# A change to a kernel

A Trainium2 kernel in raw Bass. Each change is traced through the code before it is run; then its result is given, and at the end why.

## The inputs

The reference program's inputs, by name, type and shape:

~~~text
x: float32 [8, 64, 64, 96]
L0_conv_in_proj_w: float32 [384, 96]
L0_conv_conv_w: float32 [192, 1, 3, 3]
L0_conv_conv_b: float32 [192]
L0_conv_x_proj_w: float32 [4, 38, 192]
L0_conv_dt_proj_w: float32 [4, 192, 6]
L0_conv_dt_proj_b: float32 [4, 192]
L0_conv_A_logs: float32 [768, 16]
L0_conv_Ds: float32 [768]
L0_conv_ln_g: float32 [192]
L0_conv_ln_b: float32 [192]
L0_conv_out_proj_w: float32 [96, 192]
L1_conv_W1: float32 [384, 96]
L1_conv_b1: float32 [384]
L1_conv_W2: float32 [96, 384]
L1_conv_b2: float32 [96]
L1_conv_coef: float32 [384, 3]
~~~

## The kernel

This version passes the check below. Parts that the changes do not touch are left out, as marked.

~~~python
from contextlib import ExitStack
import numpy as np
import concourse.bass as bass
from concourse import mybir
ALU = mybir.AluOpType
ACT = mybir.ActivationFunctionType
AX = mybir.AxisListType
F32 = mybir.dt.float32
F32R = mybir.dt.float32r
NB = 8
HW = 64
L = HW * HW
C = 96
# ... lines 14 to 18 left out
PADW = HW + 2
# ... lines 20 to 23 left out
HC2 = C // 2
def namer(nc, ctx, prefix):
    def sem(name):
        return ctx.enter_context(nc.semaphore(f"{prefix}_{name}"))
# ... lines 28 to 39 left out
def pre_phase(nc, ctx, T, S):
    sem = namer(nc, ctx, "pre")
# ... lines 42 to 47 left out
    xc = [T(f"xc{i}", [C, PADW, PADW]) for i in range(2)]
# ... lines 49 to 82 left out
    def gate_job(b, half, q, r):
        return NJOB * b + 8 + 6 * q + 2 + 2 * half + r
# ... lines 85 to 87 left out
    def sync(e):
        for t, n in ((win, "winT"), (cwr, "cwr"), (cb, "cb"), (cww, "cww"), (gmat, "gmat")):
            e.dma_start(t[:], S[n]).then_inc(weights_in, 16)
        def load(b):
            if b >= 2:
                e.wait_ge(split_made, b - 1)
            e.dma_start(xt[b % 2][:], S["xT"][b]).then_inc(x_in[b % 2], 16)
        def store(i, name, b, half, q):
            e.dma_start(S[name][b, half, :, q * 1024:(q + 1) * 1024], xs[:, i % NX, :]).then_inc(stored[i % NX], 16)
# ... lines 97 to 99 left out
        load(0)
        load(1)
        for b in range(NB):
            for q in range(4):
# ... lines 104 to 107 left out
                for half in range(2):
                    e.wait_ge(job_out, gate_job(b, half, q, 1) + 1)
                    store(gate_slot(b, half, q), "sz", b, half, q)
                if q == 1 and b + 2 < NB:
                    load(b + 2)
        store_wide(NB - 1, 3)
        for x in range(NX):
            e.wait_ge(stored[x], 16 * len(range(x, 16 * NB, NX)))
    def tensor(e):
# ... lines 117 to 119 left out
        def bank(job):
            if job >= NBANK:
                e.wait_ge(job_out, job - NBANK + 1)
            return ps[job % NBANK][0:C, :]
        def project(b, job, col, h0):
            o = bank(job)
            split_product(e, o, [w[:, col:col + C] for w in wins],
                          [x[:, h0 + 1:h0 + 9, 1:HW + 1] for x in xp[b % 2]]).then_inc(job_done)
        def conv(b, job, h0):
            o = bank(job)
            for t in range(9):
                i = split_product(e, o, [w[:, t, :] for w in wtap],
                                  [v[:, h0 + t // 3:h0 + t // 3 + 8, t % 3:t % 3 + HW] for v in xp[b % 2]], t == 0, t == 8)
# ... lines 133 to 136 left out
        for b in range(NB):
            e.wait_ge(split_made, b + 1)
            for r in range(8):
                project(b, NJOB * b + r, C, r * 8)
            for q in range(4):
                for r in range(2):
                    conv(b, conv_job(b, q, r), q * 16 + r * 8)
                for half in range(2):
                    for r in range(2):
                        project(b, gate_job(b, half, q, r), ND + half * C, q * 16 + r * 8)
                if q == 0 and b + 1 < NB:
                    group(b + 1)
    def vector(e):
        def stats(b):
# ... lines 151 to 158 left out
            e.scalar_tensor_tensor(mv[:, 1:2], mv[:, 0:1], mv[:, 0:1], mv[:, 1:2], ALU.mult, ALU.add).then_inc(stat_step)
# ... lines 160 to 165 left out
        def wide(b, q):
            i = wide_slot(b, q)
            acc = xs[:, i % NX, :].rearrange("p (h w) -> p h w", w=HW)
# ... lines 169 to 171 left out
            for t in range(9):
                v = xc[b % 2][:, q * 16 + t // 3:q * 16 + t // 3 + 16, t % 3:t % 3 + HW]
                if t == 0:
                    e.tensor_scalar(acc, v, cww[:, 0:1], None, ALU.mult).then_inc(tap_done)
                else:
                    e.wait_ge(tap_done, n + t)
                    e.scalar_tensor_tensor(acc, v, cww[:, t:t + 1], acc, ALU.mult, ALU.add).then_inc(tap_done)
# ... lines 179 to 191 left out
        for b in range(NB):
            for q in range(4):
                wide(b, q)
                if q == 0 and b + 1 < NB:
                    stats(b + 1)
    def scalar(e):
# ... lines 198 to 214 left out
        for b in range(NB):
            for r in range(8):
# ... lines 217 to 220 left out
                e.copy(xc[b % 2][:, r * 8 + 1:r * 8 + 9, 1:HW + 1],
                       ps[job % NBANK][0:C, :].rearrange("p (h w) -> p h w", w=HW)).then_inc(job_out)
            for q in range(4):
# ... lines 224 to 232 left out
                for half in range(2):
                    i = gate_slot(b, half, q)
                    slot_free(e, i)
                    for r in range(2):
                        job = gate_job(b, half, q, r)
                        e.wait_ge(job_done, job + 1)
                        e.activation(xs[:, i % NX, r * 512:(r + 1) * 512], ps[job % NBANK][0:C, :], ACT.Silu).then_inc(job_out)
                if q == 0 and b + 1 < NB:
                    rstd(b + 1)
                if q == 1 and b + 1 < NB:
                    normalise(b + 1)
        wide_silu(NB - 1, 3)
    def pool(e):
        for t in (xp[0][0], xp[0][1], xc[0], xp[1][0], xp[1][1], xc[1]):
            a = t[:].bitcast(F32) if t.dtype == F32R else t[:]
            for v in (a[:, 0, :], a[:, PADW - 1, :], a[:, 1:HW + 1, 0:1], a[:, 1:HW + 1, HW + 1:PADW]):
                e.memset(v, 0.0).then_inc(pads_set)
        e.wait_ge(pads_set, 24)
        for b in range(NB):
            v = xt[b % 2][:].rearrange("p (h w) -> p h w", w=HW)
            hi, lo = (t[:, 1:HW + 1, 1:HW + 1] for t in xp[b % 2])
# ... lines 254 to 256 left out
            e.tensor_copy(hi, v).then_inc(hi_made)
            e.wait_ge(hi_made, b + 1)
            e.tensor_tensor(lo, v, hi, ALU.subtract).then_inc(split_made)
    run_block(nc, sync, tensor, vector, scalar, pool)
def scan_phase(nc, ctx, T, S):
    sem = namer(nc, ctx, "scan")
# ... lines 263 to 286 left out
    psum = S["psumall"]
# ... lines 288 to 295 left out
    steps = [(b, k, ci, half) for b in range(NB) for k in range(NK) for ci in range(NCH) for half in range(2)]
# ... lines 297 to 301 left out
    ve_set = sem("ve_set")
# ... lines 303 to 328 left out
    def view(k, h, t0, n):
        if k % 2 == 0:
            return u[:, h, t0:t0 + n]
        return u[:, h, :].rearrange("p (h w) -> p w h", w=HW)[:, t0 // HW:(t0 + n) // HW, :]
    def shaped(ap, k):
        return ap if k % 2 == 0 else ap.rearrange("p (w h) -> p w h", h=HW)
# ... lines 335 to 349 left out
    def cell(un):
        b, k, ci, half, m, g, j = place(un)
        return (half * NJ + j) * NG + g
# ... lines 353 to 361 left out
    order = [("x", 0), ("dt", 0), ("dt", 1)] + [("rep", 0, i) for i in range(5)]
# ... lines 363 to 372 left out
    def sync(e):
        for t, n in consts:
            e.dma_start(t, S[n]).then_inc(consts_in, 16)
        def load_u(b):
# ... lines 377 to 379 left out
            for h in range(2):
                e.dma_start(u[:, h, :], S["xa"][b, h]).then_inc(u_in, 16)
        def spread_out(m):
# ... lines 383 to 387 left out
            e.dma_start(S["dl"][m % 2], dl).then_inc(dl_out, 16)
            e.wait_ge(dlu_made, m + 1)
            e.dma_start(S["dlu"][m % 2], dlu[:]).then_inc(dlu_out, 16)
        def spread_in(m):
            e.wait_ge(dlu_out, 16 * (m + 1))
            for j in range(NJ):
# ... lines 394 to 396 left out
                e.dma_start(dur[:, slot(m, j), :],
                            S["dlu"][m % 2, 32 * j:32 * j + 32, :].unsqueeze(1).to_broadcast([32, 4, TC])).then_inc(
                                dur_in[slot(m, j)], 16)
            e.wait_ge(dl_out, 16 * (m + 1))
            for j in range(NJ):
                if m >= 2:
                    e.wait_ge(exp_done, unit_of(m - 2, GB, j) + 1)
                e.dma_start(dlr[:, slot(m, j), :],
                            S["dl"][m % 2, 32 * j:32 * j + 32, :].unsqueeze(1).to_broadcast([32, 4, TC])).then_inc(
                                dlr_in[slot(m, j)], 16)
        def store_y(m):
            b, k, ci, half = steps[m]
            t0 = t_of(k, ci)
            e.wait_ge(y_copied, m + 1)
            e.dma_start(S["yk"][b, k, half, :, t0:t0 + TC], yt[:]).then_inc(y_stored, 16)
# ... lines 412 to 432 left out
    def tensor(e):
        def project(c, sub):
            b, k, ci, _ = steps[2 * c]
# ... lines 436 to 445 left out
        def delta(m):
            b, k, ci, half = steps[m]
            e.wait_ge(*held["dt", m])
            e.wait_ge(sx_copied, m // 2 + 1)
            for sub in range(2):
                r = e.matmul(stage[0:C, sub * 512:(sub + 1) * 512], dtw[C:C + NR, k * ND + half * C:k * ND + (half + 1) * C],
# ... lines 452 to 482 left out
        e.wait_ge(ve_set, 3)
        project(0, 0)
        project(0, 1)
# ... lines 486 to 490 left out
        for un in range(NUNIT + 12):
# ... lines 492 to 496 left out
            if n % 2 == 0:
                if x < 3 and n and n < NSTEP:
                    rep(c - 1, x + 2)
                if x in (4, 7) and c < NCHUNK:
                    project(c, x // 7)
# ... lines 502 to 508 left out
    def vector(e):
# ... lines 510 to 512 left out
        def delta(m):
            b, k, ci, half = steps[m]
            kk = k * 2 + half
# ... lines 516 to 519 left out
            e.scalar_tensor_tensor(dl, stage[0:C, :], dtb[:, kk:kk + 1], dlu[:], ALU.add, ALU.max).then_inc(dl_made)
# ... lines 521 to 525 left out
        def scan(un):
            b, k, ci, half, m, g, j = place(un)
# ... lines 528 to 543 left out
            e.tensor_tensor_scan(H[:, un % NH, ::step], decay[:, ::step], drive[:, ::step], init,
                                 ALU.mult, ALU.add).then_inc(scan_done)
        e.wait_ge(consts_in, NCONST)
        e.tensor_copy(selb[:], selbf).then_inc(ve_set)
        e.memset(c20[:], 20.0).then_inc(ve_set)
        e.tensor_scalar(ndtb[:], dtb[:], -1.0, 20.0, ALU.mult, ALU.add).then_inc(ve_set)
# ... lines 550 to 565 left out
    def scalar(e):
        def project(c):
# ... lines 568 to 570 left out
            e.copy(dts, stage[C:C + NR, :])
            e.copy(sx[:, c % 2, :], stage[0:C, :]).then_inc(sx_copied)
        def delta(m):
            b, k, ci, half = steps[m]
            kk = k * 2 + half
# ... lines 576 to 583 left out
        def rep(c, i):
            e.wait_ge(rep_done, rep_index(c, i) + 1)
            if i < NG:
                if c:
                    e.wait_ge(hc_done, unit_of(2 * c - 1, i, NJ - 1) + 1)
                else:
                    e.wait_ge(ve_set, 1)
                e.copy(crep[:, i, :], stage).then_inc(rep_out)
            else:
                if c:
                    e.wait_ge(pool_mul_done, 3 * 2 * c)
                e.copy(brep[:], stage).then_inc(rep_out)
        def exp(un):
            if un >= NUNIT:
                return
            b, k, ci, half, m, g, j = place(un)
            ae = ((k * 2 + half) * NJ + j) * NG + g
# ... lines 601 to 610 left out
        def carry(un):
# ... lines 612 to 614 left out
            e.copy(car[:, cc:cc + 1], H[:, un % NH, last:last + 1]).then_inc(carried)
        def copy_y(m):
# ... lines 617 to 619 left out
            e.copy(yt[:], yps[0:C, :]).then_inc(y_copied)
# ... lines 621 to 625 left out
        e.wait_ge(ve_set, 3)
        project(0)
# ... lines 628 to 633 left out
        for un in range(NUNIT + 12):
# ... lines 635 to 639 left out
            if n % 2 == 0:
                if 1 <= x <= 3 and n and n < NSTEP:
                    rep(c - 1, x + 1)
                if x == 8 and c < NCHUNK:
                    project(c)
# ... lines 645 to 653 left out
    def pool(e):
        def delta(m):
            b, k, ci, half = steps[m]
            e.wait_ge(dl_made, m + 1)
            e.wait_ge(u_in, 32 * (b + 1))
            e.tensor_tensor(shaped(dlu[:], k), shaped(dl, k), view(k, half, t_of(k, ci), TC), ALU.mult).then_inc(dlu_made)
# ... lines 660 to 665 left out
        def weigh(un):
            b, k, ci, half, m, g, j = place(un)
# ... lines 668 to 689 left out
def post_phase(nc, ctx, T, S):
    sem = namer(nc, ctx, "post")
    jm = T("jm", [C, C])
# ... lines 693 to 715 stand in the diff
    xu = [T(f"xu{i}", [128, 2, 512], F32R) for i in range(2)]
    hs = T("hs", [128, 2, 3, 512])
    s12 = T("s12", [128, 2, 128])
    cm = T("cm", [128, 8])
    w1s = [T(f"w1s{i}", [128, 2, HID], F32R) for i in range(2)]
    w1f = T("w1f", [128, HID])
# ... lines 722 to 745 stand in the diff
    pool_added = sem("pool_added")
    meaned = sem("meaned")
    squared = sem("squared")
# ... lines 749 to 752 left out
    gated = sem("gated")
    projected = sem("projected")
    x_squared = sem("x_squared")
    reduced = sem("reduced")
# ... lines 757 to 762 left out
    side_ve = sem("side_bank_read_ve")
    side_ac = sem("side_bank_read_ac")
    up_done = sem("up_done")
# ... lines 766 to 770 left out
    down_w_done = sem("down_w_done")
    down_h_done = sem("down_h_done")
    main_ve = sem("main_bank_read_ve")
    main_ac = sem("main_bank_read_ac")
    banks = {}
    def number(jobs, first, count, tally):
        held = []
        for key, reader in jobs:
            tally[reader] = tally.get(reader, 0) + 1
            n = len(held)
            held.append((reader, tally[reader]))
# ... lines 782 to 787 stand in the diff
                    yield ("var", b, t - 1), side_ac
                if t < 8:
                    yield ("mean", b, t), side_ve
            for n in range(16):
                yield ("project", b, n), side_ve
            for n in range(3):
                yield ("stat", b, n), side_ve
    def main_jobs():
        for b in range(NB):
            for n in range(12):
                yield ("up", b, n), main_ac if n % 2 else main_ve
            for q in range(32 + BACKLAG):
                if q < 32:
                    yield ("wide", b, q), main_ve
                if q >= BACKLAG:
                    yield ("back", b, q - BACKLAG), main_ve
# ... lines 804 to 814 stand in the diff
        return banks[key][0]
    def count(key):
        return banks[key][2]
    def take(e, key):
        o, held, _ = banks[key]
        if held:
            e.wait_ge(*held)
        return o
    terms = [(h, k, part) for k in (2, 0, 1, 3) for part in range(4) for h in range(2)]
    def adder(n):
        h, k, _ = terms[n]
        return pool_added if h and k else ve_added
    add_count = {}
    tally = {}
    for b in range(NB):
        for n in range(len(terms)):
# ... lines 831 to 846 stand in the diff
        lo, hi = half(b)
# ... lines 848 to 900 stand in the diff
                        e.wait_ge(gated, 8 * b + t - 1)
                    for h in range(2):
                        e.dma_start(sz[:, t % 2, h, :], S["sz"][b, h, :, t * 512:(t + 1) * 512]).then_inc(z_in[t % 2], 16)
                yield
# ... lines 905 to 914 stand in the diff
    def tensor(e):
# ... lines 916 to 926 stand in the diff
                    q = t - 1
                    o = take(e, ("var", b, q))
                    e.wait_ge(squared, 8 * b + q + 1)
# ... lines 930 to 932 left out
                if t < 8:
                    o = take(e, ("mean", b, t))
                    e.wait_ge(ve_added, add_count[b, 30])
                    e.wait_ge(pool_added, add_count[b, 31])
# ... lines 937 to 940 left out
            yv = y[0:C, :, :].rearrange("p a (h w) -> p a w h", w=HW)
            e.wait_ge(gated, 8 * (b + 1))
            for n in range(16):
# ... lines 944 to 950 stand in the diff
                yield
            o = take(e, ("stat", b, 0))
            e.wait_ge(reduced, 4 * (b + 1))
            e.wait_ge(ve_set, 2)
            for i in range(2):
                r = e.matmul(o[:, i:i + 1], s12[lo:hi, i, :], one[lo:hi, 0:1], start=True, stop=True)
            r.then_inc(stat1)
            o = take(e, ("stat", b, 1))
            e.wait_ge(side_ve, count(("stat", b, 0)))
# ... lines 960 to 963 left out
            o = take(e, ("stat", b, 2))
# ... lines 965 to 969 left out
        def resample(b):
            p = b % 2
            lo, hi = half(b)
            e.wait_ge(side_ve, count(("project", b, 15)))
            for n in range(12):
# ... lines 975 to 981 stand in the diff
                if t < 32:
                    o = take(e, ("wide", b, t))
                    if t == 0:
                        e.wait_ge(main_ve, count(("up", b, 10)))
                        e.wait_ge(main_ac, count(("up", b, 11)))
                        e.wait_ge(pool_set, 2)
                    for i in range(4):
                        for at in (0, 64):
                            r = e.matmul(o[at:at + 64, i * 128:(i + 1) * 128], t1v[at:at + 64, :, 4 * t + i], ut[at:at + 64, :],
                                         start=True, stop=True)
                    r.then_inc(wide_done)
                if t >= BACKLAG:
# ... lines 994 to 1003 stand in the diff
                    q = t - UPLAG
                    for i in range(3):
                        o = take(e, ("hidden", b, q, i))
                        e.wait_ge(main_ve, count(("wide", b, q)))
                        e.wait_ge(cm_step, 7 * b + 5)
# ... lines 1009 to 1029 stand in the diff
        e.memset(eps[:], 1e-5).then_inc(ve_set)
# ... lines 1031 to 1048 stand in the diff
                        w = w.rearrange("p (w h) -> p w h", h=HW)
                    else:
                        v = y[0:C, h, part * 1024:(part + 1) * 1024]
                    e.wait_ge(term_in[ring(b, n)], term_count(b, n))
                    if n >= 2:
                        e.wait_ge(adder(n - 2), add_count[b, n - 2])
                    if k:
                        e.tensor_tensor(v, v, w, ALU.add).then_inc(ve_added)
                    else:
                        e.scalar_tensor_tensor(v, w, dsum[:, h:h + 1], v, ALU.mult, ALU.add).then_inc(ve_added)
                yield
            for t in range(10):
# ... lines 1061 to 1067 left out
                if t < 8:
                    e.wait_ge(meaned, 8 * b + t + 1)
                    for h in range(2):
                        v = y[0:C, h, t * 512:(t + 1) * 512]
                        r = e.tensor_tensor(v, v, bank(("mean", b, t))[0:C, :], ALU.subtract)
                    r.then_inc(side_ve)
# ... lines 1074 to 1082 stand in the diff
                yield
            e.wait_ge(side_ve, count(("project", b, 15)))
            e.wait_ge(pool_set, 2)
# ... lines 1086 to 1097 stand in the diff
            if b:
                e.wait_ge(stat3, b)
            e.tensor_copy(cm[:, 0:2], bank(("stat", b, 0))[:, 0:2]).then_inc(side_ve)
            e.wait_ge(stat2, b + 1)
            e.tensor_copy(cm[:, 2:4], bank(("stat", b, 1))[:, 0:2]).then_inc(side_ve)
            e.wait_ge(side_ve, count(("stat", b, 1)))
# ... lines 1104 to 1118 left out
            if b >= 2:
                e.wait_ge(main_ve, count(("hidden", b - 2, 31, 2)))
            e.tensor_tensor(b1p[:, p, :], bank(("stat", b, 2))[:, 0:3], b1[:], ALU.add).then_inc(side_ve)
            e.wait_ge(side_ve, count(("stat", b, 2)))
            e.tensor_tensor(b1a[:, p, :], b1p[:, p, :], co[:, :, 2], ALU.mult).then_inc(cm_step)
            e.wait_ge(cm_step, 7 * b + 6)
            e.tensor_tensor(b1a[:, p, :], b1a[:, p, :], co[:, :, 1], ALU.add).then_inc(cm_step)
            yield
        def resample(b):
            p = b % 2
            lo, hi = half(b)
            for n in range(12):
                if n % 2 == 0:
                    e.wait_ge(up_done, 12 * b + n + 1)
                    if b:
                        e.wait_ge(down_h_done, 12 * b)
                    e.tensor_copy(t1[:, n * 512:(n + 1) * 512], bank(("up", b, n))[:]).then_inc(main_ve)
                yield
            for t in range(32 + BACKLAG):
                if t < 32:
                    e.wait_ge(hi_made, 32 * b + t + 1)
                    e.tensor_tensor(xu[1][:, t % 2, :], bank(("wide", b, t))[:], xu[0][:, t % 2, :], ALU.subtract).then_inc(main_ve)
                if t >= BACKLAG:
# ... lines 1142 to 1153 stand in the diff
                        v = hs[:, q % 2, i, :]
                        e.wait_ge(lin_made, 96 * b + 3 * q + i + 1)
# ... lines 1156 to 1166 stand in the diff
        interleave(gather, resample)
    def scalar(e):
# ... lines 1169 to 1175 stand in the diff
                    q = t - 2
                    e.wait_ge(scaled, 8 * b + q + 1)
                    for h in range(2):
                        v = y[0:C, h, q * 512:(q + 1) * 512]
                        r = e.activation(v, v, ACT.Identity, bias=lnb[:, h:h + 1], scale=lng[:, h:h + 1])
                    r.then_inc(affine_made)
                if 1 <= t < 9:
                    q = t - 1
                    v = rs[:, q % 2, :]
                    e.wait_ge(var_summed, 8 * b + q + 1)
                    if 8 * b + q >= 2:
                        e.wait_ge(scaled, 8 * b + q - 1)
                    e.activation(v, bank(("var", b, q))[0:C, :], ACT.Ln, bias=eps[0:C, :]).then_inc(side_ac)
                    e.wait_ge(side_ac, count(("var", b, q)))
                    e.activation(v, v, ACT.Exp, scale=-0.5).then_inc(rstd_made)
                if t < 8:
                    e.wait_ge(side_ve, count(("mean", b, t)))
                    if 8 * b + t:
                        e.wait_ge(var_summed, 8 * b + t)
                    e.activation(sq[:], y[0:C, :, t * 512:(t + 1) * 512], ACT.Square).then_inc(squared)
                yield
            for _ in range(16):
                yield
# ... lines 1199 to 1205 stand in the diff
            yield
            e.wait_ge(cm_step, 7 * b + 1)
            e.activation(cm[:, 5:6], cm[:, 4:5], ACT.Ln, bias=eps[:], scale=-1.0).then_inc(cm_ln)
            e.wait_ge(cm_ln, b + 1)
            e.activation(cm[:, 6:7], cm[:, 5:6], ACT.Exp, scale=-0.5).then_inc(cm_rstd)
            yield
            yield
            yield
        def resample(b):
            p = b % 2
            for n in range(12):
                if n % 2:
                    e.wait_ge(up_done, 12 * b + n + 1)
                    if b:
                        e.wait_ge(down_h_done, 12 * b)
                    e.copy(t1[:, n * 512:(n + 1) * 512], bank(("up", b, n))[:]).then_inc(main_ac)
                yield
            for t in range(32 + BACKLAG):
                if t < 32:
# ... lines 1225 to 1227 left out
                    e.copy(xu[0][:, t % 2, :], bank(("wide", b, t))[:]).then_inc(hi_made)
                if UPLAG <= t < 32 + UPLAG:
                    q = t - UPLAG
                    for i in range(3):
                        e.wait_ge(hidden_done, 96 * b + 3 * q + i + 1)
                        e.wait_ge(cm_step, 7 * (b + 1))
                        if 32 * b + q >= 2:
                            e.wait_ge(back_done, 32 * b + q - 1)
# ... lines 1236 to 1257 stand in the diff
                        w = w.rearrange("p (w h) -> p w h", h=HW)
                    else:
                        v = y[0:C, h, part * 1024:(part + 1) * 1024]
# ... lines 1261 to 1282 stand in the diff
def build_program(nc, S):
    with ExitStack() as top:
        psum = top.enter_context(nc.psum_tensor("psum", [128, 4096], F32))
        S["psumall"] = psum
        S["psum"] = [psum[:, i * 512:(i + 1) * 512] for i in range(8)]
        for name, shape in (("xa", [NB, 2, C, L]), ("sz", [NB, 2, C, L]), ("yk", [NB, NK, 2, C, L]),
                            ("dl", [2, C, TC]), ("dlu", [2, C, TC])):
            S[name] = nc.dram_tensor(f"scr_{name}", shape, F32, kind="Internal").ap()
        for phase in (pre_phase, scan_phase, post_phase):
            with ExitStack() as ctx:
                def T(n, shape, dt=F32):
                    return ctx.enter_context(nc.sbuf_tensor(n, shape, dt))
                phase(nc, ctx, T, S)
def halves(a):
    r = np.zeros((128,) + a.shape[1:], a.dtype)
    r[0:HC2], r[64:64 + HC2] = a[0:HC2], a[HC2:]
    return r
def constants():
    f = np.float32
    group = np.kron(np.eye(32), np.ones((3, 3)))
    ni, d = np.meshgrid(np.arange(4), np.arange(32), indexing="ij")
    p = (d * 4 + ni).ravel()
    selb = np.zeros((C, 8, 128), f)
# ... lines 1306 to 1310 left out
    sely = np.zeros((128, 32), f)
    sely[p, d.ravel()] = 1
    def mask(edge):
        r = np.ones(128)
# ... lines 1315 to 1317 left out
    def operator(edge):
        return np.real(np.fft.ifft(np.fft.fft(np.eye(128), axis=0) * mask(edge)[:, None], axis=0))
    up = 2 * operator(1.0)[:, ::2]
    dn = operator(0.5)[::2, :]
# ... lines 1322 to 1328 stand in the diff
    wi = k["L0_conv_in_proj_w"]
    xp = k["L0_conv_x_proj_w"]
    wx = np.zeros((NK, C + NR, ND), np.float32)
    wx[:, 0:32] = xp[:, 6:38]
    wx[:, C:] = xp[:, 0:6]
# ... lines 1334 to 1340 stand in the diff
        "cb": k["L0_conv_conv_b"].reshape(2, C).T,
        "wx": wx.reshape(NK, C + NR, 2, C).transpose(3, 0, 2, 1),
        "dtw": k["L0_conv_dt_proj_w"].transpose(2, 0, 1).reshape(NR, NK * ND),
        "dtb": k["L0_conv_dt_proj_b"].reshape(NK, 2, C).transpose(2, 0, 1).reshape(C, NK * 2),
        "ds": k["L0_conv_Ds"].reshape(NK, 2, C).transpose(2, 1, 0),
# ... lines 1346 to 1352 stand in the diff
        "coef": k["L1_conv_coef"].reshape(3, 128, 3).transpose(1, 0, 2),
        "b2": k["L1_conv_b2"].reshape(1, C),
    }
    return {n: np.ascontiguousarray(v) for n, v in a.items()}
def kernel(**inputs):
# ... lines 1358 to 1360 left out
    data.update(constants())
    nc = _bacc.Bacc("TRN2", target_bir_lowering=False, num_devices=1)
    arrays, S = {}, {}
# ... lines 1364 to 1370 stand in the diff
~~~

## The check

Each version is built for the chip and then run in the instruction-level simulator with its race detector on. The run must end, and the outputs must be finite and agree with the reference within bounds. A version can fail by a data race, a semaphore race, a deadlock, NaN or inf, wrong values, a read of memory that it has not written, or a refusal by the build. The simulator fills memory that was never written with NaN and refuses most reads of bytes that still belong to an earlier tile.

## Change 1, to the kernel above

~~~diff
--- before.py
+++ after.py
@@ -693,23 +693,25 @@
     lng = T("lng", [C, 2])
     lnb = T("lnb", [C, 2])
     eps = T("eps2", [128, 1])
-    wo = T("wo", [C, 2, 128])
+    wo = T("wo", [C, 2, C])
     w1t = T("w1t", [128, HID])
     b1 = T("b1", [128, 3])
-    w2s = T("w2s", [128, 3, 128])
+    w2s = T("w2s", [128, 3, C])
     co = T("co", [128, 3, 3])
     b2 = T("b2", [1, C])
+    crb = T("crb", [128, C])
     ut = T("ut", [128, 128])
-    dn = T("dn", [128, 128])
+    dn = T("dn", [128, 64])
     g2 = T("g2", [128, 128])
-    one = T("one", [128, 64])
+    one = T("one", [128, 128])
     ds = T("ds", [C, 2, NK])
     dsum = T("dsum", [C, 2])
     y = T("y", [128, 2, L])
-    x1 = T("x1", [128, HW, C])
+    x1 = T("x1", [128, C, HW])
     t1 = T("t1", [128, 64 * 128])
-    t2 = T("t2", [128, 128, C])
-    tmp = T("tmp", [C, 2, 1024])
+    t2 = T("t2", [128, C, 128])
+    NTERM = 4
+    tmp = T("tmp", [C, NTERM, 1024])
     sz = T("szt", [C, 2, 2, 512])
     sq = tmp[:, 0, :].rearrange("p (a l) -> p a l", a=2)
     rs = tmp[:, 1, :].rearrange("p (a l) -> p a l", a=2)
@@ -722,24 +724,26 @@
     b1p = T("b1p", [128, 2, 3])
     b1a = T("b1a", [128, 2, 3])
     cr = T("cr", [1, C])
-    w2t = t2[:, 0:3, :]
     t1v = t1[:, :].rearrange("p (c h) -> p c h", h=128)
     t3 = t1[:, 0:C * 64]
     ps = S["psum"]
     NRES = 6
     NRING = 12
     UPLAG, BACKLAG = 1, 3
+    IDLE = 4
     consts = ((jm[:], "jmat"), (lng[:], "lng"), (lnb[:], "lnb"), (wo[:], "woT"), (w1t[:], "w1T"), (b1[:], "b1"),
-              (w2t, "w2T"), (co[:], "coef"), (b2[:], "b2"), (ut[0:64, :], "upT"), (ut[64:128, :], "upT"),
+              (w2s[:], "w2T"), (co[:], "coef"), (b2[:], "b2"), (ut[0:64, :], "upT"), (ut[64:128, :], "upT"),
               (dn[:], "dnT"), (g2[:], "gmat2"), (ds[:], "ds"))
     NCONST = 16 * len(consts)
     consts_in = sem("consts_in")
     ve_set = sem("ve_set")
     pool_set = sem("pool_set")
     cr_sum = sem("cr_sum")
+    cr_spread = sem("cr_spread")
+    bias_added = sem("bias_added")
     x1_in = [sem(f"x1_in{i}") for i in range(2)]
     x1_out = [sem(f"x1_out{i}") for i in range(2)]
-    y_in = sem("y_in")
+    y_in = [sem(f"y_in{i}") for i in range(4)]
     term_in = [sem(f"term_in{i}") for i in range(NRING)]
     z_in = [sem(f"z_in{i}") for i in range(2)]
     ve_added = sem("ve_added")
@@ -782,6 +786,7 @@
             banks[key] = (ps[first + n % count], held[n - count] if n >= count else None, tally[reader])
     def side_jobs():
         yield ("cr",), side_ve
+        yield ("crb",), side_ve
         for b in range(NB):
             for t in range(9):
                 if t >= 1:
@@ -804,11 +809,11 @@
                 if UPLAG <= q < 32 + UPLAG:
                     for i in range(3):
                         yield ("hidden", b, q - UPLAG, i), main_ve
-            for n in range(25):
-                if n % 2 == 0 and n:
+            for n in range(13):
+                if n < 12:
+                    yield ("down_w", b, n), main_ac
+                if n:
                     yield ("down_h", b, n - 1), main_ve
-                if n < 24:
-                    yield ("down_w", b, n), main_ac
     number(side_jobs(), NRES, 8 - NRES, {})
     number(main_jobs(), 0, NRES, {})
     def bank(key):
@@ -831,16 +836,16 @@
             tally[adder(n)] = tally.get(adder(n), 0) + 1
             add_count[b, n] = tally[adder(n)]
     def ring(b, n):
-        return n % NRING if b == 0 else n % 2
+        return n % NRING if b == 0 else n % NTERM
     def term_tile(b, n):
         if b == 0:
-            r = t2[0:C, :, :].rearrange("p a c -> p (a c)").rearrange("p (n l) -> p n l", l=1024)
+            r = t2[0:C, :, :].rearrange("p c a -> p (c a)").rearrange("p (n l) -> p n l", l=1024)
             return r[:, n % NRING, :]
-        return tmp[:, n % 2, :]
+        return tmp[:, n % NTERM, :]
     def term_count(b, n):
         if b == 0:
             return 16 * (n // NRING + 1)
-        return 16 * (len(range(n % 2, 32, NRING)) + (b - 1) * 16 + n // 2 + 1)
+        return 16 * (len(range(n % NTERM, 32, NRING)) + (b - 1) * (32 // NTERM) + n // NTERM + 1)
     def half(b):
         return 64 * (b % 2), 64 * (b % 2) + 64
     def xb(b):
@@ -848,53 +853,68 @@
         return x1[lo:hi, :, :]
     def xsq(b):
         lo, hi = half(b)
-        return y[lo:hi, :, :].rearrange("p a l -> p (a l)")[:, 0:HW * C].rearrange("p (w c) -> p w c", c=C)
+        return y[lo:hi, :, :].rearrange("p a l -> p (a l)")[:, 0:HW * C].rearrange("p (c w) -> p c w", w=HW)
+    SLOTS = IDLE + 32 + 10 + 16 + 8 + 4
+    LEAD = IDLE + 16
+    def pace(n):
+        if n < 12:
+            return 0
+        if n < 20:
+            return 2
+        if n < 46:
+            return 1
+        return 2
     def interleave(gather, resample):
-        side = gather(0)
-        for _ in range(59):
+        side = (None for b in range(NB) for _ in gather(b))
+        for _ in range(SLOTS + LEAD):
             next(side)
+        done = SLOTS + LEAD
         for b in range(NB):
             for n, _ in enumerate(resample(b)):
-                if n == 11:
-                    for _ in side:
-                        pass
-                if n == 12:
-                    side = gather(b + 1) if b + 1 < NB else iter(())
-                for _ in range(1 + (n < 24)):
-                    next(side, None)
+                for _ in range(pace(n)):
+                    if done < min(SLOTS * (b + 2) + LEAD, SLOTS * NB):
+                        next(side)
+                        done += 1
+            while done < min(SLOTS * (b + 2) + LEAD, SLOTS * NB):
+                next(side)
+                done += 1
         for _ in side:
             pass
     def sync(e):
         for t, n in consts:
             e.dma_start(t, S[n]).then_inc(consts_in, 16)
         def gather(b):
-            nr = NRING if b == 0 else 2
+            nr = NRING if b == 0 else NTERM
             def load(n):
                 h, k, part = terms[n]
                 src = S["yk"][b, k, h] if k else S["xa"][b, h]
                 if b == 0 and n == 0:
-                    e.wait_ge(side_ve, count(("cr",)))
-                    e.wait_ge(ve_set, 5)
+                    e.wait_ge(side_ve, count(("crb",)))
                 if b and n == 0:
                     e.wait_ge(var_summed, 8 * b)
-                if b and n == 1:
                     e.wait_ge(scaled, 8 * b)
                 if n >= nr:
                     e.wait_ge(adder(n - nr), add_count[b, n - nr])
                 e.dma_start(term_tile(b, n), src[:, part * 1024:(part + 1) * 1024]).then_inc(term_in[ring(b, n)], 16)
-            if b >= 2:
-                e.wait_ge(x1_out[b % 2], 16 * (b // 2))
-            e.dma_start(xb(b).rearrange("p w c -> p (w c)"), S["xh"][b]).then_inc(x1_in[b % 2], 16)
             if b:
                 e.wait_ge(reduced, 4 * b)
-            for h in range(2):
-                e.dma_start(y[0:C, h, :], S["yk"][b, 0, h]).then_inc(y_in, 16)
-            for n in range(nr - 1):
+            for part in range(4):
+                cols = slice(part * 1024, (part + 1) * 1024)
+                e.dma_start(y[0:C, :, cols], S["yk"][b, 0, :, :, cols].rearrange("a p l -> p a l")).then_inc(y_in[part], 16)
+                if part == 0:
+                    load(0)
+                    load(1)
+            for n in range(2, nr - 1):
                 load(n)
+            for _ in range(IDLE):
+                yield
             for n in range(len(terms)):
                 if n + nr - 1 < len(terms):
                     load(n + nr - 1)
                 yield
+            if b >= 2:
+                e.wait_ge(x1_out[b % 2], 16 * (b // 2))
+            e.dma_start(xb(b).rearrange("p c w -> p (c w)"), S["xh"][b]).then_inc(x1_in[b % 2], 16)
             for t in range(10):
                 if t < 8:
                     if 8 * b + t >= 2:
@@ -905,10 +925,10 @@
             for _ in range(16 + 8 + 4):
                 yield
         def resample(b):
-            for _ in range(12 + 32 + BACKLAG + 25):
-                yield
-            e.wait_ge(main_ve, count(("down_h", b, 23)))
-            e.dma_start(S["out"][b], xb(b).rearrange("p w c -> p (w c)")).then_inc(x1_out[b % 2], 16)
+            for _ in range(12 + 32 + BACKLAG + 13):
+                yield
+            e.wait_ge(main_ve, count(("down_h", b, 11)))
+            e.dma_start(S["out"][b], xb(b).rearrange("p c w -> p (c w)")).then_inc(x1_out[b % 2], 16)
         interleave(gather, resample)
         for i in range(2):
             e.wait_ge(x1_out[i], 16 * (NB // 2))
@@ -916,11 +936,14 @@
         e.wait_ge(consts_in, NCONST)
         o = take(e, ("cr",))
         for i in range(3):
-            r = e.matmul(o[0:1, 0:C], co[:, i, 0:1], w2t[:, i, :], start=i == 0, stop=i == 2)
+            r = e.matmul(o[0:1, 0:C], co[:, i, 0:1], w2s[:, i, :], start=i == 0, stop=i == 2)
         r.then_inc(cr_sum)
+        o = take(e, ("crb",))
+        e.wait_ge(side_ve, count(("cr",)))
+        e.matmul(o[:, 0:C], one[0:1, :], cr[:], start=True, stop=True).then_inc(cr_spread)
         def gather(b):
             lo, hi = half(b)
-            for _ in range(32):
+            for _ in range(IDLE + 32):
                 yield
             for t in range(10):
                 if 1 <= t < 9:
@@ -944,7 +967,7 @@
                 o = take(e, ("project", b, n))
                 for w in range(4):
                     for h in range(2):
-                        r = e.matmul(o[lo:hi, w * 128:(w + 1) * 128], yv[:, h, 4 * n + w, :], wo[:, h, :], start=h == 0, stop=h == 1)
+                        r = e.matmul(o[lo:hi, w * C:(w + 1) * C], yv[:, h, 4 * n + w, :], wo[:, h, :], start=h == 0, stop=h == 1)
                 r.then_inc(projected)
                 yield
             for _ in range(8):
@@ -975,7 +998,7 @@
                 o = take(e, ("up", b, n))
                 for i in range(4):
                     for at, c in ((0, 0), (64, HC2)):
-                        r = e.matmul(o[at:at + 64, i * 128:(i + 1) * 128], xb(b)[:, :, 4 * n + i + c], ut[lo:hi, :], start=True, stop=True)
+                        r = e.matmul(o[at:at + 64, i * 128:(i + 1) * 128], xb(b)[:, 4 * n + i + c, :], ut[lo:hi, :], start=True, stop=True)
                 r.then_inc(up_done)
                 yield
             for t in range(32 + BACKLAG):
@@ -994,10 +1017,9 @@
                     q = t - BACKLAG
                     o = take(e, ("back", b, q))
                     e.wait_ge(main_ve, count(("hidden", b, q, 2)))
-                    e.wait_ge(ve_set, 5)
                     for i in range(4):
                         for j in range(3):
-                            r = e.matmul(o[:, i * 128:(i + 1) * 128], hs[:, q % 2, j, i * 128:(i + 1) * 128], w2s[:, j, :],
+                            r = e.matmul(o[:, i * C:(i + 1) * C], hs[:, q % 2, j, i * 128:(i + 1) * 128], w2s[:, j, :],
                                          start=j == 0, stop=j == 2)
                     r.then_inc(back_done)
                 if UPLAG <= t < 32 + UPLAG:
@@ -1009,21 +1031,17 @@
                         split_product(e, o[:], [w[:, p, i * 128:(i + 1) * 128] for w in w1s],
                                       [x[:, q % 2, :] for x in xu]).then_inc(hidden_done)
                 yield
-            for n in range(25):
-                if n % 2 == 0 and n:
-                    c0 = 4 * (n - 1) - 4
+            for n in range(13):
+                if n < 12:
+                    o = take(e, ("down_w", b, n))
+                    e.wait_ge(main_ve, count(("back", b, 31)))
+                    for i in range(8):
+                        r = e.matmul(o[:, i * 64:(i + 1) * 64], t2[:, 8 * n + i, :], dn[:], start=True, stop=True)
+                    r.then_inc(down_w_done)
+                if n:
                     o = take(e, ("down_h", b, n - 1))
                     e.wait_ge(main_ac, count(("down_w", b, n - 1)))
-                    e.wait_ge(side_ve, count(("cr",)))
-                    e.matmul(o[lo:hi, :], dn[:, 0:64], t3[:, c0 * 64:(c0 + 8) * 64], start=True, stop=False)
-                    e.matmul(o[lo:hi, :], one[0:1, :], cr[0:1, c0:c0 + 8].unsqueeze(2).to_broadcast([1, 8, 64]),
-                             start=False, stop=True).then_inc(down_h_done)
-                if n < 24:
-                    o = take(e, ("down_w", b, n))
-                    e.wait_ge(main_ve, count(("back", b, 31)))
-                    for i in range(4):
-                        r = e.matmul(o[:, i * 128:(i + 1) * 128], t2[:, :, 4 * n + i], dn[:], start=True, stop=True)
-                    r.then_inc(down_w_done)
+                    e.matmul(o[lo:hi, :], dn[:], t3[:, (n - 1) * 512:n * 512], start=True, stop=True).then_inc(down_h_done)
                 yield
         interleave(gather, resample)
     def vector(e):
@@ -1031,18 +1049,19 @@
         e.memset(one[:], 1.0).then_inc(ve_set)
         e.wait_ge(consts_in, NCONST)
         e.tensor_reduce(dsum[:], ds[:], AX.X, ALU.add).then_inc(ve_set)
-        e.memset(w2s[:], 0.0).then_inc(ve_set)
-        e.wait_ge(ve_set, 4)
-        e.tensor_copy(w2s[:, :, 0:C], w2t).then_inc(ve_set)
         e.wait_ge(cr_sum, 1)
         e.tensor_tensor(cr[:], bank(("cr",))[0:1, 0:C], b2[:], ALU.add).then_inc(side_ve)
+        e.wait_ge(cr_spread, 1)
+        e.tensor_copy(crb[:], bank(("crb",))[:, 0:C]).then_inc(side_ve)
         def gather(b):
             p = b % 2
             lo, hi = half(b)
-            e.wait_ge(y_in, 32 * (b + 1))
+            for _ in range(IDLE):
+                yield
             for n in range(32):
                 h, k, part = terms[n]
                 if adder(n) is ve_added:
+                    e.wait_ge(y_in[part], 16 * (b + 1))
                     w = term_tile(b, n)
                     if k % 2:
                         v = y[0:C, h, :].rearrange("p (h w) -> p w h", w=HW)[:, part * 16:part * 16 + 16, :]
@@ -1074,9 +1093,9 @@
                 yield
             e.wait_ge(x1_in[b % 2], 16 * (b // 2 + 1))
             for n in range(16):
-                v = xb(b)[:, 4 * n:4 * n + 4, :]
+                v = xb(b)[:, :, 4 * n:4 * n + 4]
                 e.wait_ge(projected, 16 * b + n + 1)
-                e.tensor_tensor(v, v, bank(("project", b, n))[lo:hi, :].rearrange("p (w c) -> p w c", c=128)[:, :, 0:C],
+                e.tensor_tensor(v, v, bank(("project", b, n))[lo:hi, 0:4 * C].rearrange("p (w c) -> p c w", c=C),
                                 ALU.add).then_inc(side_ve)
                 yield
             for _ in range(4):
@@ -1086,12 +1105,12 @@
             if b:
                 e.wait_ge(stat1, b)
             for c0, at in ((0, 0), (HC2, 64)):
-                e.tensor_reduce(s12[lo:hi, 0, at:at + HC2], xb(b).rearrange("p w c -> p c w")[:, c0:c0 + HC2, :], AX.X,
+                e.tensor_reduce(s12[lo:hi, 0, at:at + HC2], xb(b)[:, c0:c0 + HC2, :], AX.X,
                                 ALU.add).then_inc(reduced)
                 yield
             e.wait_ge(x_squared, 4 * (b + 1))
             for c0, at in ((0, 0), (HC2, 64)):
-                e.tensor_reduce(s12[lo:hi, 1, at:at + HC2], xsq(b).rearrange("p w c -> p c w")[:, c0:c0 + HC2, :], AX.X,
+                e.tensor_reduce(s12[lo:hi, 1, at:at + HC2], xsq(b)[:, c0:c0 + HC2, :], AX.X,
                                 ALU.add).then_inc(reduced)
                 yield
             e.wait_ge(stat1, b + 1)
@@ -1142,12 +1161,12 @@
                     q = t - BACKLAG
                     e.wait_ge(back_done, 32 * b + q + 1)
                     if b:
-                        e.wait_ge(down_w_done, 24 * b)
+                        e.wait_ge(down_w_done, 12 * b)
                     else:
                         e.wait_ge(ve_added, add_count[0, 30])
                         e.wait_ge(pool_added, add_count[0, 31])
-                    e.tensor_copy(t2[:, 4 * q:4 * q + 4, :],
-                                  bank(("back", b, q))[:].rearrange("p (h c) -> p h c", c=128)[:, :, 0:C]).then_inc(main_ve)
+                    e.tensor_copy(t2[:, :, 4 * q:4 * q + 4],
+                                  bank(("back", b, q))[:, 0:4 * C].rearrange("p (h c) -> p c h", c=C)).then_inc(main_ve)
                 if UPLAG <= t < 32 + UPLAG:
                     q = t - UPLAG
                     for i in range(3):
@@ -1156,11 +1175,11 @@
                         e.scalar_tensor_tensor(v, bank(("hidden", b, q, i))[:], b1p[:, p, i:i + 1], v, ALU.add,
                                                ALU.mult).then_inc(main_ve)
                 yield
-            for n in range(25):
-                if n % 2 == 0 and n:
-                    c0 = 4 * (n - 1) - 4
-                    xc = xb(b)[:, :, c0:c0 + 8].rearrange("p w c -> p c w")
-                    e.wait_ge(down_h_done, 12 * b + n // 2)
+            e.wait_ge(bias_added, 4 * (b + 1))
+            for n in range(13):
+                if n:
+                    xc = xb(b)[:, 8 * (n - 1):8 * n, :]
+                    e.wait_ge(down_h_done, 12 * b + n)
                     e.tensor_tensor(xc, xc, bank(("down_h", b, n - 1))[lo:hi, :].rearrange("p (c w) -> p c w", w=64),
                                     ALU.add).then_inc(main_ve)
                 yield
@@ -1169,7 +1188,7 @@
         e.wait_ge(consts_in, NCONST)
         e.wait_ge(ve_set, 1)
         def gather(b):
-            for _ in range(32):
+            for _ in range(IDLE + 32):
                 yield
             for t in range(10):
                 if t >= 2:
@@ -1199,7 +1218,7 @@
             e.wait_ge(side_ve, count(("project", b, 15)))
             e.wait_ge(projected, 16 * (b + 1))
             for i in range(4):
-                e.activation(xsq(b)[:, 16 * i:16 * i + 16, :], xb(b)[:, 16 * i:16 * i + 16, :], ACT.Square).then_inc(x_squared)
+                e.activation(xsq(b)[:, 24 * i:24 * i + 24, :], xb(b)[:, 24 * i:24 * i + 24, :], ACT.Square).then_inc(x_squared)
                 yield
             for _ in range(4):
                 yield
@@ -1236,22 +1255,29 @@
                         e.activation(hs[:, q % 2, i, :], bank(("hidden", b, q, i))[:], ACT.Identity, bias=b1a[:, p, i:i + 1],
                                      scale=co[:, i, 2:3]).then_inc(lin_made)
                 yield
-            for n in range(25):
-                if n < 24:
-                    e.wait_ge(down_w_done, 24 * b + n + 1)
+            for n in range(13):
+                if n < 12:
+                    e.wait_ge(down_w_done, 12 * b + n + 1)
                     e.wait_ge(wide_done, 32 * (b + 1))
-                    e.copy(t3[:, n * 256:(n + 1) * 256].rearrange("p (c w) -> p c w", w=64),
-                           bank(("down_w", b, n))[:].rearrange("p (c w) -> p c w", w=128)[:, :, 0:64]).then_inc(main_ac)
+                    e.copy(t3[:, n * 512:(n + 1) * 512], bank(("down_w", b, n))[:]).then_inc(main_ac)
                 yield
         interleave(gather, resample)
     def pool(e):
         e.memset(t1[:, HC2 * 128:], 0.0).then_inc(pool_set)
         e.memset(s12[:], 0.0).then_inc(pool_set)
+        before_bias = [None]
+        after_bias = [None]
+        def past_bias():
+            if after_bias[0]:
+                e.wait_ge(bias_added, after_bias[0])
+                after_bias[0] = None
         def gather(b):
-            e.wait_ge(y_in, 32 * (b + 1))
+            for _ in range(IDLE):
+                yield
             for n in range(32):
                 h, k, part = terms[n]
                 if adder(n) is pool_added:
+                    e.wait_ge(y_in[part], 16 * (b + 1))
                     w = term_tile(b, n)
                     if k % 2:
                         v = y[0:C, h, :].rearrange("p (h w) -> p w h", w=HW)[:, part * 16:part * 16 + 16, :]
@@ -1261,22 +1287,40 @@
                     e.wait_ge(term_in[ring(b, n)], term_count(b, n))
                     if n >= 2:
                         e.wait_ge(adder(n - 2), add_count[b, n - 2])
+                    past_bias()
                     e.tensor_tensor(v, v, w, ALU.add).then_inc(pool_added)
+                    before_bias[0] = pool_added, add_count[b, n]
                 yield
             for t in range(10):
                 if t >= 2:
                     q = t - 2
                     e.wait_ge(affine_made, 8 * b + q + 1)
                     e.wait_ge(z_in[q % 2], 32 * (4 * b + q // 2 + 1))
+                    past_bias()
                     for h in range(2):
                         v = y[0:C, h, q * 512:(q + 1) * 512]
                         r = e.tensor_tensor(v, v, sz[:, q % 2, h, :], ALU.mult)
                     r.then_inc(gated)
+                    before_bias[0] = gated, 8 * b + q + 1
                 yield
             for _ in range(16 + 8 + 4):
                 yield
         def resample(b):
-            for _ in range(12 + 32 + BACKLAG + 25):
+            lo, hi = half(b)
+            for _ in range(12):
+                yield
+            if b == 0:
+                e.wait_ge(side_ve, count(("crb",)))
+            e.wait_ge(up_done, 12 * (b + 1))
+            e.wait_ge(reduced, 4 * (b + 1))
+            e.wait_ge(x_squared, 4 * (b + 1))
+            e.wait_ge(*before_bias[0])
+            for i in range(4):
+                v = xb(b)[:, 24 * i:24 * i + 24, :]
+                e.tensor_tensor(v, v, crb[lo:hi, 24 * i:24 * i + 24].unsqueeze(2).to_broadcast([64, 24, HW]),
+                                ALU.add).then_inc(bias_added)
+            after_bias[0] = 4 * (b + 1)
+            for _ in range(32 + BACKLAG + 13):
                 yield
         interleave(gather, resample)
     run_block(nc, sync, tensor, vector, scalar, pool)
@@ -1322,7 +1366,7 @@
     return {"gmat": (group / 3).astype(f), "gmat2": halves(halves((group / (3 * L)).astype(f)).T),
             "jmat": np.full((C, C), 1 / ND, f), "selb": selb, "sely": sely,
             "upT": np.ascontiguousarray(up.T).astype(f),
-            "dnT": np.concatenate([dn.T, np.zeros((128, 64))], axis=1).astype(f)}
+            "dnT": np.ascontiguousarray(dn.T).astype(f)}
 def lay_out(i):
     k = {n: np.asarray(v) for n, v in i.items()}
     x = k["x"]
@@ -1334,7 +1378,7 @@
     wx[:, 64:96] = xp[:, 6:38]
     a = {
         "xT": x.reshape(NB, L, C).transpose(0, 2, 1),
-        "xh": x.reshape(NB, HW, HW * C),
+        "xh": x.transpose(0, 1, 3, 2).reshape(NB, HW, C * HW),
         "winT": wi.T,
         "cwr": np.broadcast_to(k["L0_conv_conv_w"].reshape(ND, 9)[0:C].T[None], (C, 9, C)),
         "cww": k["L0_conv_conv_w"].reshape(ND, 9)[C:],
@@ -1346,7 +1390,7 @@
         "alog": k["L0_conv_A_logs"].reshape(NK, 2, NJ, 32, NG, 4).transpose(3, 5, 0, 1, 2, 4).reshape(128, -1),
         "lng": k["L0_conv_ln_g"].reshape(2, C).T,
         "lnb": k["L0_conv_ln_b"].reshape(2, C).T,
-        "woT": np.pad(k["L0_conv_out_proj_w"].T.reshape(2, C, C).transpose(1, 0, 2), ((0, 0), (0, 0), (0, 32))),
+        "woT": k["L0_conv_out_proj_w"].T.reshape(2, C, C).transpose(1, 0, 2),
         "w1T": halves(k["L1_conv_W1"].T),
         "b1": k["L1_conv_b1"].reshape(3, 128).T,
         "w2T": k["L1_conv_W2"].T.reshape(3, 128, C).transpose(1, 0, 2),
@@ -1364,7 +1408,7 @@
     for name, a in data.items():
         arrays[f"in_{name}"] = a
         S[name] = nc.dram_tensor(f"in_{name}", a.shape, mybir.dt.from_np(a.dtype), kind="ExternalInput").ap()
-    S["out"] = nc.dram_tensor("out_0_dram", (NB, HW, HW * C), F32, kind="ExternalOutput").ap()
+    S["out"] = nc.dram_tensor("out_0_dram", (NB, HW, C * HW), F32, kind="ExternalOutput").ap()
     build_program(nc, S)
     r = _run(nc, [arrays], core_ids=[0])
-    return np.asarray(r.results[0]["out_0_dram"]).reshape(NB, HW, HW, C)
+    return np.asarray(r.results[0]["out_0_dram"]).reshape(NB, HW, C, HW).transpose(0, 1, 3, 2)
~~~

### Trace

1. Hunks in order.
 - Post tensors: `wo`, `w2s` lose padding; `crb` [128,96] is new; `dn` is [128,64]; `one` is [128,128]; `x1`, `t2` become channel-major; `tmp` gets 4 slots.
 - Constants: `w2s` is loaded directly. Semaphores: `cr_spread`, `bias_added`, four `y_in`.
 - Job lists: `crb` is added; the down loop has 13 trips.
 - Ring helpers use NTERM; `interleave` is rewritten with SLOTS, LEAD, `pace`.
 - Sync: y in four parts, the x1 load moved later, a new final wait.
 - Tensor: `crb` matmul, unpadded project/back, 8-channel down_w, down_h without the bias matmul.
 - Vector: `ve_set` waits removed, `crb` copy, channel-major views, a bias wait.
 - Scalar: new square and down_w copies. Pool: bias add. Host: new layouts.

2. Space. Large tiles in bytes per partition: y 32768, x1 24576, t1 32768, t2 49152, tmp 16384, sz 8192, xu 8192, hs 12288, w1s 6144. That is 190464. The rest (s12 1024, w1t and w1f 3072, wo 768, w2s 1152, jm 384, b2, crb and cr 1152, ut, dn, g2 and one 1792, and under 200 of small ones) brings about 200000. The Trainium skill's SBUF page gives about 208 KiB usable, 212992 bytes, so it fits with over 12 KiB to spare.

3. Startup. Removed are `memset(w2s)`, `wait_ge(ve_set, 4)` and the copy. Remaining `ve_set` increments: eps, one, dsum, so 3. Printed waits are `ve_set, 1` (scalar) and `ve_set, 2` (stat); both waits for 5 are gone. Is `one[0:1, :]` written before the crb matmul? That matmul waits `side_ve, count(("cr",))`, incremented by the cr add, which Vector issues after the memset. The VectorE queue is strict FIFO and the Trainium skill's Vector page says the next op does not start until the pipe empties, so the cr add finishes after the memset.

4. `dsum` is now read as a pointer scalar with no direct wait, and the Vector page warns that same-engine read-after-write can be stale. The chain here: the dsum reduce, then the cr add incrementing `side_ve`, then Tensor's crb matmul incrementing `cr_spread`, then Vector's `e.wait_ge(cr_spread, 1)`. The first dsum use follows that wait, so a semaphore round trip stands between them. The same chain covers `cr`: the crb matmul waits for it explicitly.

5. Side banks: cr is job 0 (bank 6), crb job 1 (bank 7), mean 0 job 2 (bank 6, held by side_ve 1), var 0 job 3 (bank 7, held by side_ve 2). Tensor issues in that order, and Vector's two side_ve increments agree. Output [128,96] from lhsT [1,128] and rhs [1,96] is legal.

6. Split y loads. A term with odd k touches columns of every part, yet waits only `y_in[part]`. Is that enough? Terms start with k=2. Vector takes h=0, n=0,2,4,6, parts 0 to 3; Pool takes h=1, n=1,3,5,7, parts 0 to 3. Each therefore waits on all four semaphores before any odd k. Vector's k=0, h=1 terms (n=9) follow its own four waits, and `adder(n - 2)` orders them after Pool's n=7. Each part has one DMA per b, so 16*(b+1) is exact.

7. Term rings. For b=1, n=0: slot 0 carried n=0,12,24 of b=0, so the count is 16*(3+0+0+1)=64, right. For b=7, n=31: slot 3 carried 3,15,27; 16*(3+48+7+1) is right. Slots 0 and 1 alias sq and rs; both `var_summed, 8 * b` and `scaled, 8 * b` precede load(0). Slots 2 and 3 hold terms only. Refill waits `adder(n - 4)`, so no two DMAs on one semaphore are in flight.

8. Interleave. SLOTS is 4+32+10+16+8+4=74. Sync and Pool yield 4+32+10+28=74. Scalar yields 36+10+16+4+4+1+3=74. Some Tensor and Vector stat lines are left out, so their last yields cannot be counted; the rest fits. A resample has 12+35+13=60 yields; pace gives 16+26+28=70, and the while loop adds 4. Initially 94 steps are taken: all of gather(0) and 20 of gather(1), 16 terms. All engines share this order.

9. Sync deadlock question. x1_in(b) waits x1_out of b-2. It is traced past slot 36 of gather(b), during resample(b-1), whereas the out DMA of b-2 is issued when resample(b-2) ends, earlier in the queue. The y load of b+1 waits `reduced, 4 * (b + 1)`, from gather(b), also earlier. No cycle appears.

10. Pool bias. It writes x1 in place at step 12 of resample(b). Readers of x1: up (`up_done, 12 * (b + 1)`), sums (`reduced`), squares (`x_squared`); Vector's project adds precede the reduces. crb is covered once by `side_ve, count(("crb",))`. Before it Pool has only its share of the first 16 terms of b+1, whose partners Vector and sync reach before the ups too, so up can finish. `before_bias` is set by then; for b=7 it is gated of b=7. The later add waits `bias_added, 4 * (b + 1)`, and the out DMA waits for that add. Operands are SBUF only, legal for Pool, and the batches just before and after use the other partition half.

11. Shapes. Project fills 4*96=384 columns; the "p (w c) -> p c w" view gives [64,96,4], matching `xb(b)[:, :, 4n:4n+4]`. Each project and back group finishes before the next start in its bank, so clearing written-bits does no harm. Up reads [64,64] per channel. Back writes t2[:, :, 4q:4q+4]; down_w takes [128,128] per channel with dn [128,64], 8*64=512 columns. t3 chunk n is channels 8n to 8n+7, and down_h reads that chunk into [64,512]. Host xh and out transposes undo each other.

12. Down counts: 12 down_w and 12 down_h per b. At n=12 Vector waits 12b+12, right. t2 reuse waits 12*b down_w; t1 reuse waits 12*b down_h; t3 writing waits wide_done 32(b+1). Job order down_w n, then down_h n-1 matches Tensor. t3 ends at column 6144, where the zeroed t1 tail starts.

13. Weighing: every suspicion followed on printed lines closed. The riskiest new access is Pool's in-place bias add on x1, closed by the waits on up_done, reduced and x_squared before and `bias_added` after. The residual doubts are the unprinted stat yields and dsum's indirect ordering. The forecast is a pass.

Verdict before the run: it passes the check (chance of passing: 84 in 100).

### Result

The version passed the check. It also gave the right result on a Trainium2 chip.

## Why change 1 passed

A near version failed with a data race:

~~~text
RaceCondition: Single-core race (core 0)
WRITE(tmp) without proper synchronization with prior op WRITE(tmp) that updates post_term_in1 to 64, but this WRITE only waited on post_term_in1 >= 48. Both are SDMA packets (numbered per (queue, engine) ring, over the whole run, in the order their producers registered them): prior is packets on HWDGE queue of SP (qSPDynamicHW) engines 0,1,2,3,4,5,6,7,8,9,10,11,12,13,14,15 (#2536 on engine 0); current is packets on HWDGE queue of SP (qSPDynamicHW) engines 0,1,2,3,4,5,6,7,8,9,10,11,12,13,14,15 (#2540 on engine 0): same ring (engine 0), but no packet from #2536 up to (not including) #2540 carrie [cut]
[cut]
~~~

From that version to this one:

~~~diff
--- before.py
+++ after.py
@@ -885,5 +885,5 @@
             e.dma_start(t, S[n]).then_inc(consts_in, 16)
         def gather(b):
-            nr = NRING if b == 0 else 2
+            nr = NRING if b == 0 else NTERM
             def load(n):
                 h, k, part = terms[n]
@@ -1266,4 +1266,10 @@
         e.memset(t1[:, HC2 * 128:], 0.0).then_inc(pool_set)
         e.memset(s12[:], 0.0).then_inc(pool_set)
+        before_bias = [None]
+        after_bias = [None]
+        def past_bias():
+            if after_bias[0]:
+                e.wait_ge(bias_added, after_bias[0])
+                after_bias[0] = None
         def gather(b):
             for _ in range(IDLE):
@@ -1282,5 +1288,7 @@
                     if n >= 2:
                         e.wait_ge(adder(n - 2), add_count[b, n - 2])
+                    past_bias()
                     e.tensor_tensor(v, v, w, ALU.add).then_inc(pool_added)
+                    before_bias[0] = pool_added, add_count[b, n]
                 yield
             for t in range(10):
@@ -1289,8 +1297,10 @@
                     e.wait_ge(affine_made, 8 * b + q + 1)
                     e.wait_ge(z_in[q % 2], 32 * (4 * b + q // 2 + 1))
+                    past_bias()
                     for h in range(2):
                         v = y[0:C, h, q * 512:(q + 1) * 512]
                         r = e.tensor_tensor(v, v, sz[:, q % 2, h, :], ALU.mult)
                     r.then_inc(gated)
+                    before_bias[0] = gated, 8 * b + q + 1
                 yield
             for _ in range(16 + 8 + 4):
@@ -1305,10 +1315,11 @@
             e.wait_ge(reduced, 4 * (b + 1))
             e.wait_ge(x_squared, 4 * (b + 1))
+            e.wait_ge(*before_bias[0])
             for i in range(4):
                 v = xb(b)[:, 24 * i:24 * i + 24, :]
                 e.tensor_tensor(v, v, crb[lo:hi, 24 * i:24 * i + 24].unsqueeze(2).to_broadcast([64, 24, HW]),
                                 ALU.add).then_inc(bias_added)
-                yield
-            for _ in range(32 + BACKLAG - 4 + 13):
+            after_bias[0] = 4 * (b + 1)
+            for _ in range(32 + BACKLAG + 13):
                 yield
         interleave(gather, resample)
~~~

The likeliest break is the handoff from the preloaded terms to the loop in sync's `gather`. For b >= 1 the new code always issues `load(0)` and `load(1)`, then `for n in range(2, nr - 1)`, then `load(n + nr - 1)` from n=0. Each term is loaded once only if nr is at least 3. With `nr = NRING if b == 0 else NTERM` nr is 4: loads 0 and 1, then 2, then the loop starts at 3. For b=0 nr is 12: 0, 1, 2 to 10, then 11.

The near version kept nr at 2. The range is then empty and the loop begins with `load(1)`, a second time. For b=1, slot 1 had received n=1, 13 and 25, hence 48; the first `load(1)` raises it to 64. The second has n=1, below nr, so it waits on no adder, and both write slot 1 of `tmp`. That is the message's pair: prior updates `post_term_in1` to 64, current waited only on 48. The message does not print b; b=1 follows from the 48.

The rule is in the message and the DMA page: two DMAs on one ring are not ordered in their writes. The surplus 16 would also let term 5's wait for 80 pass early (not run). In the earlier kernel `for n in range(nr - 1)` preloaded only term 0, so nr of 2 was safe there.

The trace in hindsight. The forecast was right. No step's conclusion is found false, though step 3 leaves out the Vector page's remark that a next op which is not held starts earlier; the pass bears out its conclusion. Steps 7, 9 and 10 carried most of the verdict. Step 7 checked the counts 64 and 16*(3+48+7+1) and the `adder(n - 4)` refill, all of which recount. It never listed the loads in order, so it did not test whether preload and loop meet without repeating a term, which is where the near version broke. The conclusion that no two DMAs on one semaphore are in flight holds because nr is 4, a line not quoted. Step 8 rested on left-out stat yields; the pass settles that doubt and the dsum order for the simulator. The chip gave the right result as well.

To carry over. When a ring's depth and its preload both change, write out the load indices through the preload and the first loop trip for each depth, and check that each index occurs once and that the counts expect it.
